# A change to a kernel

A Trainium2 kernel in raw Bass. Each change is traced through the code before it is run; then its result is given, and at the end why.

## The inputs

From the reference program:

~~~python
kernel_name = 'mk_vit_tower_d1_tok_img768_r4_a660a4'
~~~

The reference program's inputs, by name, type and shape:

~~~text
x: float32 [64, 3, 96, 96]
L0_tok_W: float32 [768, 192]
L0_attn_W_attn: float32 [576, 192]
L0_attn_b_attn: float32 [576]
L0_attn_W_o: float32 [192, 192]
L0_attn_b_o: float32 [192]
L0_ffn_router_w: float32 [8, 192]
L0_ffn_w1: float32 [8, 192, 768]
L0_ffn_b1: float32 [8, 768]
L0_ffn_w2: float32 [8, 768, 192]
L0_ffn_b2: float32 [8, 192]
~~~

## The kernel

This version passes the check below. Parts that the changes do not touch are left out, as marked.

~~~python
from contextlib import ExitStack
import numpy as np
import concourse.bass as bass
from concourse import mybir
F32 = mybir.dt.float32
F16 = mybir.dt.float16
BF16 = mybir.dt.bfloat16
U32 = mybir.dt.uint32
ALU = mybir.AluOpType
ACT = mybir.ActivationFunctionType
AX = mybir.AxisListType
B, CIN, IMG, PATCH = 64, 3, 96, 16
SIDE = IMG // PATCH
T = SIDE * SIDE
C, HEADS = 192, 12
HD = C // HEADS
E, F = 8, 768
DTOK = CIN * PATCH * PATCH
KT = DTOK // 128
TI = 3
TT = TI * T
NT = -(-B // TI)
HC = C // 2
HCP = 112
HH = HEADS // 2
GH = 3
NG = HEADS // GH
KEYS = GH * T
GC = GH * HD
VC = GC + GH
FC = F // 128
LAST = B * T - (NT - 1) * TT
TOPK = 2
ST_ = 128
NS = TOPK * B * T // ST_ + E - 1
ROW = C + 4
TOKEN, FIRST, GAP, SECOND = range(C, ROW)
SPARE = NS * ST_
S_X, S_W = 2.0 ** 8, 2.0 ** 10
S_XW = S_X * S_W
S_Q, S_V, S_P, S_G = 2.0 ** 6, 2.0 ** 8, 2.0 ** 12, 2.0 ** 6
EPS = 1e-5
PRODUCTS = [(0, 0), (0, 1), (1, 0)]
LAST_COLUMN = 2 * 127
LOADED = 8
CR = 2
def DONE(t):
    return t + 1 + CR
def FREE2(t):
    return t + 1
def FREE1(t):
    return t + CR
def build(nc, xt, wtok, wqkv, wo, wr, w1, w2, idf, idh, selq, causal, selv, hmask, vmask, vones, eid,
          before, tileno, tokens, real, empty, slots, yrows, out):
    ds = bass.ds
    ctx = ExitStack()
    with ctx:
        def sb(name, shape, dt=F32):
            return ctx.enter_context(nc.sbuf_tensor(name, shape, dt))
        def sem(name):
            return ctx.enter_context(nc.semaphore(name))
        H = sb("H", [TT, NT * C])
        XN = sb("XN", [HC + 1, NT * 4 * TT], F16)
        W1 = [sb(f"W1{p}", [HC + 1, E * 2 * F], F16) for p in "hl"]
        W2E = FC * C + C
        W2 = [sb(f"W2{p}", [128, E * W2E], F16) for p in "hl"]
        ST = sb("ST", [TT, NT * 6])
        MEAN = sb("MEAN", [TT, NT])
        VAR = sb("VAR", [TT, NT])
        DM = sb("DM", [TT, NT])
        SCALE = sb("SCALE", [128, 1])
        RS = sb("RS", [TT, NT])
        EPSV = sb("EPSV", [TT, 1])
        ONE = sb("ONE", [1, 128], F16)
        IDF = sb("IDF", [128, 128])
        IDH = sb("IDH", [128, 128], F16)
        SELQ = sb("SELQ", [T, TT], BF16)
        CAUS = sb("CAUS", [T, T], BF16)
        SELV = sb("SELV", [TT, TI * KEYS], F16)
        HM = sb("HM", [HC, HH * TT], F16)
        VM = sb("VM", [KEYS, C])
        VO = sb("VO", [KEYS, GH], F16)
        EID = sb("EID", [TT, E])
        WA = [sb(f"WA{p}", [HC + 1, 2 * 3 * C], F16) for p in "hl"]
        WO = [sb(f"WO{p}", [HC + 1, 2 * C], F16) for p in "hl"]
        WR = [sb(f"WR{p}", [HC, 2 * E], F16) for p in "hl"]
        WSTG = sb("WSTG", [128, 2 * F])
        REG = sb("REG", [128, max(6 * KT * TT, NT * ROW)])
        XW = KT * TT
        XHL = REG[:, 4 * XW:6 * XW].bitcast(F16)
        Y = [REG[0:TT, p * NT * C // 2:(p + 1) * NT * C // 2].bitcast(F16) for p in range(2)]
        RB = REG[0:TT, 0:NT * ROW]
        RBH = RB.bitcast(F16)
        KW = 2 * HH * TT
        KBR = sb("KBR", [128, 2 * KW])
        KB = [KBR[0:HC, p * KW:(p + 1) * KW].bitcast(F16) for p in range(2)]
        WT = [KBR[:, p * KT * C // 2:(p + 1) * KT * C // 2].bitcast(F16) for p in range(2)]
        cut = [0]
        def after(cols):
            cut[0] += cols
            return KBR[:, cut[0] - cols:cut[0]]
        XR = [after(C) for _ in range(2)]
        XM = [after(ROW - C) for _ in range(2)]
        YO = [after(C) for _ in range(2)]
        IDX = [after(1).bitcast(U32) for _ in range(2)]
        MATCH = [after(1) for _ in range(2)]
        GATE = [after(1) for _ in range(2)]
        BEFORE = after(64).bitcast(F16)[0:TT]
        ONES = after(64).bitcast(F16)[0:TT]
        TILENO, TOKENS, REAL = after(NS), after(NT)[0:TT], after(1)[0:TT]
        EXPF, EXPI = after(NS), after(NS).bitcast(mybir.dt.int32)
        PASSED = after(NS * (E - 1))
        CNTI = after(E).bitcast(mybir.dt.int32)
        CUM = [after(2 * E) for _ in range(2)]
        START = after(E)
        JUNK, JUNK2 = after(1), after(1)[0:1]
        DW = TI * (TT + T)
        PTR = sb("PTR", [128, 2 * NG * DW])
        PT = [PTR[0:KEYS, p * NG * DW:(p + 1) * NG * DW].bitcast(F16) for p in range(2)]
        SMALL = [(wtok, WT, 128, KT * C), (wqkv, WA, HC + 1, 6 * C), (wo, WO, HC + 1, 2 * C), (wr, WR, HC, 2 * E)]
        RAW, LANDED, at = [], [], 0
# ... lines 122 to 125 left out
        G = PTR[:, 0:2 * F]
        GP = [PTR[:, (2 + p) * F:(3 + p) * F].bitcast(F16) for p in range(2)]
        BATCHES, at = [], 0
# ... lines 129 to 133 left out
        XF = sb("XF", [TT, 2 * C])
        XP = sb("XP", [TT, 2 * 2 * C], F16)
        QM = [sb(f"QM{p}", [HC, 2 * 2 * DW], F16) for p in "hl"]
        KP = [sb(f"KP{p}", [HC, 2 * 2 * TT], F16) for p in "hl"]
        VP = [sb(f"VP{p}", [TT, 2 * C], F16) for p in "hl"]
        VB = [sb(f"VB{p}", [KEYS, 2 * TI * NG * VC], F16) for p in "hl"]
        LG = VB[0][:, 0:2 * NT * E].bitcast(F32)
        MX = sb("MX", [TT, 2 * HEADS])
        PR = sb("PR", [TT, 2 * HEADS * T])
        RD = sb("RD", [TT, 2 * HEADS])
        YF = sb("YF", [TT, 2 * C])
        YT = sb("YT", [HC + 1, 2 * 4 * ST_], F16)
        M8 = PR[:, 0:NT * E]
        I8 = PR[:, NT * E:2 * NT * E].bitcast(U32)
        OH = [WSTG[0:TT, n * NT * E:(n + 1) * NT * E] for n in range(2)]
        OWN = [WSTG[0:TT, (2 + n) * NT * E:(3 + n) * NT * E] for n in range(2)]
        SLOTS = WSTG[0:TT, 4 * NT * E:5 * NT * E]
        CHOSEN = WSTG[0:TT, 5 * NT * E:5 * NT * E + NT * E // 2].bitcast(F16)
        RT = PR[:, 2 * NT * E:2 * NT * E + 8 * NT]
        SLOTI = PR[:, 2 * NT * E + 8 * NT:2 * NT * E + 10 * NT].bitcast(U32)
        PSA = ctx.enter_context(nc.psum_tensor("PSA", [128, 8 * 512], F32))
        def bank(n, rows, cols, dt=F32):
            v = PSA[0:rows, n * 512:(n + 1) * 512]
            return (v.bitcast(dt) if dt != F32 else v)[:, 0:cols]
        const_in, consts_set = sem("const_in"), sem("consts_set")
        raw_in = [sem(f"raw_in{n}") for n in range(4)]
# ... lines 160 to 182 left out
        rank_mm, count, dispatched = sem("rank_mm"), sem("count"), sem("dispatched")
        rows_in = [sem(f"rows_in{n}") for n in range(2)]
        meta_in = [sem(f"meta_in{n}") for n in range(2)]
        match_done, gate_done, xr_mm, xt_done = sem("match_done"), sem("gate_done"), sem("xr_mm"), sem("xt_done")
        up_mm, gelu_done, gh_done, gl_done, down_mm, y_done = [sem(n) for n in ("up_mm", "gelu_done", "gh_done", "gl_done", "down_mm", "y_done")]
# ... lines 188 to 190 left out
        CONSTS = [(IDF, idf), (IDH, idh), (SELQ, selq), (CAUS, causal), (SELV, selv), (HM, hmask), (VM, vmask), (VO, vones), (EID, eid)]
        LATER = [(BEFORE, before), (TILENO, tileno), (TOKENS, tokens), (REAL, real)]
        ROUTED = 15
        FILLS = 12
        block = ctx.enter_context(nc.Block())
        def xs(slot, k):
            return REG[:, (2 * slot + k) * XW:(2 * slot + k + 1) * XW]
        def xhl(u, p):
            return XHL[:, (2 * u + p) * XW:(2 * u + p + 1) * XW]
        def htile(t):
            return H[:, ds(t * C, C)]
        def xn(t, p, c):
            return XN[:, ds(t * (4 * TT) + (2 * p + c) * TT, TT)]
        def diag(buf, u, n):
            return buf[:, u * n * DW:(u + 1) * n * DW].rearrange("p (b q) -> p b q", q=TT + T)[:, :, 0:T]
        def kbd(p, u):
            return KB[p][:, u * KW:(u + 1) * KW]
        def vbd(p, u):
            return VB[p][:, u * TI * NG * VC:(u + 1) * TI * NG * VC]
        def heads(ap):
            return ap.rearrange("p (h k) -> p h k", h=HEADS)
        def row_part(N, t, u, at, cols):
            return XP[:, u * 2 * C + at:u * 2 * C + at + cols] if N is N1 else RBH[:, ds(t * (2 * ROW) + at, cols)]
        PIECES = 2 * E
        N1_STEPS = (NT - 2) // 4
        W1_STEPS = PIECES // 2 - N1_STEPS
        W2_STEPS = (NT - 4) // 2 - W1_STEPS
        OP_STEPS = PIECES // 2 - W2_STEPS
        def w1_piece(work, i, u):
            at = (i * 2 + u) * F
            work(i * 2 + u, u, W1, at, WSTG[0:HC + 1, u * F:(u + 1) * F])
        def w2_piece(work, i, u):
            at = (i * 2 + u) * (W2E // 2)
            work(i * 2 + (u + PIECES), u, W2, at, WSTG[:, u * F:u * F + W2E // 2])
        @block.sync
        def _(sp):
            def patches(pair, slot):
                sp.dma_start(REG[:, slot * 2 * XW:(slot + 1) * 2 * XW].rearrange("p (t c) -> p t c", t=2),
                             xt[ds(pair * 2, 2), :, :].rearrange("t p c -> p t c")).then_inc(x_in[slot], 16)
            sp.dma_start(LANDED[0], wtok).then_inc(raw_in[0], 16)
            patches(0, 0)
            patches(1, 1)
            LOOPED = (NT // 2 - 3) // 2
            with sp.Fori(0, LOOPED) as i:
                for slot in range(2):
                    sp.wait_ge(xl_done, i * 4 + (2 * slot + 2 + CR))
                    patches(i * 2 + (2 + slot), slot)
            for n in range(1, len(SMALL)):
                sp.dma_start(LANDED[n], SMALL[n][0]).then_inc(raw_in[n], 16)
            for dst, src in CONSTS:
                sp.dma_start(dst[:, :], src).then_inc(const_in, 16)
            for pair in range(2 + 2 * LOOPED, NT // 2):
                sp.wait_ge(xl_done, 2 * (pair - 1) + CR)
                patches(pair, pair % 2)
            with sp.Fori(0, PIECES // 2) as i:
                for u in range(2):
                    sp.wait_ge(w_lo, i * 2 + (u + 1))
                    sp.dma_start(WSTG[0:HCP, u * F:(u + 1) * F], w1[:, ds((i * 2 + u) * F, F)]).then_inc(w_in[u], 16)
            with sp.Fori(0, PIECES // 2) as i:
                for u in range(2):
                    sp.wait_ge(w_lo, i * 2 + (PIECES + u + 1))
                    sp.dma_start(WSTG[:, u * F:u * F + W2E // 2], w2[:, ds((i * 2 + u) * (W2E // 2), W2E // 2)]).then_inc(w_in[u], 16)
            sp.dma_start(slots.rearrange("(p n) c -> p (n c)", p=ST_), empty.rearrange("(p n) c -> p (n c)", p=ST_)).then_inc(empty_in, 16)
            sp.wait_ge(s_mm, DONE(NT - 1))
            for dst, src in LATER:
                sp.dma_start(dst, src).then_inc(later_in, 16)
            sp.wait_ge(dispatched, 16 * TOPK * NT)
            sp.wait_ge(empty_in, 16)
            def load_rows(s, u, free):
                at = ds(s * ST_, ST_)
                if free:
                    sp.wait_ge(xr_mm, FREE2(s))
                sp.dma_start(XR[u], slots[at, 0:C]).then_inc(rows_in[u], 16)
                if free:
                    sp.wait_ge(gate_done, FREE2(s))
                sp.dma_start(XM[u], slots[at, C:ROW]).then_inc(meta_in[u], 16)
            load_rows(0, 0, False)
            load_rows(1, 1, False)
            with sp.Fori(0, (NS - 3) // 2) as i:
                for u in range(2):
                    load_rows(i * 2 + (2 + u), u, True)
            load_rows(NS - 1, 0, True)
            for u in range(2):
                sp.wait_ge(y_stored[u], 16 * ((NS + 1 - u) // 2))
            for n, (t, tiles, home) in enumerate(BATCHES):
                rows = yrows[t * TT * TOPK:min((t + tiles) * TT, B * T) * TOPK, :].rearrange("(t p k) c -> p t (k c)", t=tiles, k=TOPK)
                sp.dma_start(home.rearrange("p (t c) -> p t c", t=tiles), rows).then_inc(parts_in[n], 16)
            for n, (t, tiles, home) in enumerate(BATCHES):
                sp.wait_ge(summed, 2 * n + 2)
                sp.dma_start(out[t * TT:min((t + tiles) * TT, B * T), :].rearrange("(t p) c -> p t c", t=tiles),
                             H[0:home.shape[0], t * C:(t + tiles) * C].rearrange("p (t c) -> p t c", c=C)).then_inc(out_stored, 16)
            sp.wait_ge(out_stored, 16 * len(BATCHES))
        @block.gpsimd
        def _(gp):
            for s in (kbl_done, yl_done):
                gp.sem_inc(s, CR)
            fills = [(EPSV[:, :], EPS / S_X ** 2), (ONE[:, :], S_G), (SCALE[:, :], S_W), (XN[HC:HC + 1, :], 0.0),
                     (XN[HC:HC + 1, :].rearrange("p (t c) -> p t c", t=NT)[:, :, 0:2 * TT], S_X),
                     (YT[HC:HC + 1, :], 0.0), (YT[HC:HC + 1, :].rearrange("p (t c) -> p t c", t=2)[:, :, 0:2 * ST_], S_X)]
            fills += [(buf[p][:, :], 0.0) for buf in (QM, VB) for p in range(2)]
            for n, (dst, value) in enumerate(fills):
                if n:
                    gp.wait_ge(consts_set, n)
                nc.gpsimd.memset(dst, value).then_inc(consts_set, 1)
            gp.wait_ge(consts_set, len(fills))
            gp.wait_ge(const_in, 16 * len(CONSTS))
            nc.gpsimd.tensor_copy(VB[0][:, :].rearrange("p (n c) -> p n c", c=VC)[:, :, GC:VC],
                                  VO[:, :].unsqueeze(1).to_broadcast([KEYS, 2 * TI * NG, GH])).then_inc(consts_set, 1)
            gp.wait_ge(consts_set, FILLS)
            gp.wait_ge(small_lo, len(SMALL))
            nc.gpsimd.memset(PTR[:, :], 0.0).then_inc(pt_zero, 1)
            gp.sem_inc(w_lo, 2)
            def piece_low(n, u, to, at, raw):
                gp.wait_ge(w_hi, n + 1)
                nc.gpsimd.tensor_tensor(to[1][0:raw.shape[0], ds(at, raw.shape[1])], raw,
                                        to[0][0:raw.shape[0], ds(at, raw.shape[1])], ALU.subtract).then_inc(w_lo, 1)
            def keys_low(t, u):
                gp.wait_ge(kl_done, DONE(t))
                gp.wait_ge(s_mm, FREE2(t))
                nc.gpsimd.tensor_tensor(
                    kbd(1, u).rearrange("p (c h k) -> p c h k", c=2, h=HH),
                    KP[1][:, u * 2 * TT:(u + 1) * 2 * TT].rearrange("p (c k) -> p c k", c=2).unsqueeze(2).to_broadcast([HC, 2, HH, TT]),
                    HM[:, :].rearrange("p (h k) -> p h k", h=HH).unsqueeze(1).to_broadcast([HC, 2, HH, TT]),
                    ALU.mult).then_inc(kbl_done, 1)
            def y_low(t, u):
                gp.wait_ge(yh_done, t + 1)
                nc.gpsimd.tensor_tensor(Y[1][:, ds(t * C, C)], YF[:, u * C:(u + 1) * C], Y[0][:, ds(t * C, C)], ALU.subtract).then_inc(yl_done, 1)
            with gp.Fori(0, N1_STEPS) as i:
                for u in range(2):
                    w1_piece(piece_low, i, u)
            keys_low(0, 0)
            keys_low(1, 1)
            keys_low(2, 0)
            with gp.Fori(0, W1_STEPS) as i:
                for u in range(2):
                    t = i * 2 + (1 + u)
                    y_low(t - 1, u)
                    keys_low(t + 2, 1 - u)
                    w1_piece(piece_low, i + N1_STEPS, u)
            with gp.Fori(0, W2_STEPS) as i:
                for u in range(2):
                    t = i * 2 + (2 * W1_STEPS + 1 + u)
# ... lines 333 to 339 left out
            y_low(NT - 1, 1)
            with gp.Fori(0, OP_STEPS) as i:
                for u in range(2):
                    w2_piece(piece_low, i + W2_STEPS, u)
# ... lines 344 to 351 left out
            for t in range(NT):
                n = TT if t < NT - 1 else LAST
                for k in range(TOPK):
                    gp.indirect_dma_start(out=slots, out_offset=bass.IndirectOffsetOnAxis(ap=SLOTI[0:n, k * NT + t:k * NT + t + 1], axis=0),
                                          in_=RB[0:n, t * ROW:(t + 1) * ROW], in_offset=None).then_inc(dispatched, 16)
            def store_rows(s, u, first=False):
                if not first:
                    gp.wait_ge(store_turn, s)
                gp.wait_ge(y_done, DONE(s))
                nc.gpsimd.tensor_tensor(JUNK[0:1, :], CUM[0][0:1, 0:1], CUM[0][0:1, 0:1], ALU.add).then_inc(store_turn, 1)
                gp.indirect_dma_start(out=yrows, out_offset=bass.IndirectOffsetOnAxis(ap=IDX[u], axis=0),
                                      in_=YO[u], in_offset=None).then_inc(y_stored[u], 16)
            store_rows(0, 0, True)
            with gp.Fori(0, (NS - 1) // 2) as i:
                for v in (1, 2):
                    store_rows(i * 2 + v, v % 2)
        @block.scalar
        def _(act):
            for s in (xh_done, h_done, N1[1], N1[4], qh_done, kh_done, vh_done, p_done, pth_done, yt_done, N2[1], N2[4], gelu_done, gh_done):
                act.sem_inc(s, CR)
            def small_hi_part(n):
                act.wait_ge(raw_in[n], 16)
                nc.scalar.activation(SMALL[n][1][0][:, :], RAW[n], ACT.Copy, scale=S_W).then_inc(small_hi, 1)
            small_hi_part(0)
            def patch_hi(t, u, slot, k, landed):
                act.wait_ge(x_in[slot], landed)
                act.wait_ge(emb_mm, FREE2(t))
                nc.scalar.activation(xhl(u, 0), xs(slot, k), ACT.Copy, scale=S_X).then_inc(xh_done, 1)
            def h_out(t, u):
                act.wait_ge(emb_mm, DONE(t))
                nc.scalar.activation(htile(t), bank(u, TT, C), ACT.Copy, scale=1 / S_XW).then_inc(h_done, 1)
            patch_hi(0, 0, 0, 0, 16)
            with act.Fori(0, (NT - 2) // 4) as i:
                for v in range(4):
                    t, ahead = i * 4 + v, v + 1
                    patch_hi(t + 1, ahead % 2, ahead // 2 % 2, ahead % 2, i * 16 + (16 if ahead < 4 else 32))
                    h_out(t, v % 2)
            patch_hi(NT - 1, 1, 0, 1, 16 * (NT // 4 + 1))
# ... lines 390 to 393 left out
            def deviation(mv, done):
                act.wait_ge(mv, 6)
                nc.scalar.activation(RS[:, :], VAR[:, :], ACT.Sqrt, bias=EPSV[:, 0:1], scale=1 / (C * S_X ** 2)).then_inc(done, 1)
            def norm_hi(N, t, u):
                act.wait_ge(N[0], DONE(t))
                act.wait_ge(N[3], FREE2(t))
                nc.scalar.activation(row_part(N, t, u, 0, C), XF[:, u * C:(u + 1) * C], ACT.Copy).then_inc(N[1], 1)
            def norm_out(N, t, u):
                act.wait_ge(N[3], DONE(t))
                if N is N1:
                    nc.scalar.activation(XN[0:HC, ds(t * (4 * TT), 4 * TT)], bank(2 + u, HC, 4 * TT, F16), ACT.Copy).then_inc(N[4], 1)
                else:
                    act.wait_ge(r_mm, FREE2(t))
                    nc.scalar.activation(YT[0:HC, u * 4 * ST_:(u + 1) * 4 * ST_].rearrange("p (n q) -> p n q", q=ST_)[:, :, 0:TT],
                                         bank(2 + u, HC, 4 * TT, F16).rearrange("p (n q) -> p n q", q=TT), ACT.Copy).then_inc(N[4], 1)
            def piece_hi(n, u, to, at, raw):
                act.wait_ge(w_in[u], (n - u) * 8 + 16)
                nc.scalar.activation(raw, raw, ACT.Copy, scale=S_W).then_inc(w_scaled, 1)
                act.wait_ge(w_scaled, n + 1)
                nc.scalar.activation(to[0][0:raw.shape[0], ds(at, raw.shape[1])], raw, ACT.Copy).then_inc(w_hi, 1)
            def norm(N, pieces):
                norm_hi(N, 0, 0)
                with act.Fori(0, N1_STEPS) as i:
                    for v in range(4):
                        norm_hi(N, i * 4 + (v + 1), (v + 1) % 2)
                        norm_out(N, i * 4 + v, v % 2)
                        if pieces and v % 2:
                            w1_piece(piece_hi, i, v // 2)
                norm_hi(N, NT - 1, 1)
                norm_out(N, NT - 2, 0)
                norm_out(N, NT - 1, 1)
            act.wait_ge(consts_set, 1)
            deviation(mv_done, sd_done)
            norm(N1, True)
            def qkv_hi(t, u):
                act.wait_ge(qk_mm, DONE(t))
# ... lines 430 to 440 left out
            def exps(t, u):
                act.wait_ge(sub_done, DONE(t))
                pr = PR[:, u * HEADS * T:(u + 1) * HEADS * T]
                nc.scalar.activation(pr, pr, ACT.Exp, scale=HD ** -0.5 / S_Q ** 2).then_inc(p_done, 1)
            def y_hi(t, u):
                act.wait_ge(yf_done, DONE(t))
                nc.scalar.activation(Y[0][:, ds(t * C, C)], YF[:, u * C:(u + 1) * C], ACT.Copy).then_inc(yh_done, 1)
            def probs_hi(t, u):
                act.wait_ge(pt_mm, DONE(t))
                act.wait_ge(o_mm, FREE2(t))
                nc.scalar.activation(diag(PT[0], u, NG), bank(3, KEYS, NG * TT).rearrange("p (b q) -> p b q", q=T), ACT.Copy,
                                     scale=S_P).then_inc(pth_done, 1)
# ... lines 453 to 458 left out
            probs_hi(0, 0)
            with act.Fori(0, W1_STEPS) as i:
                for u in range(2):
                    t = i * 2 + (1 + u)
# ... lines 463 to 466 left out
                    w1_piece(piece_hi, i + N1_STEPS, u)
            with act.Fori(0, W2_STEPS) as i:
                for u in range(2):
                    t = i * 2 + (2 * W1_STEPS + 1 + u)
# ... lines 471 to 485 left out
            def y_out(t, u):
                    act.wait_ge(yt_mm, DONE(t))
                    act.wait_ge(op_mm, FREE2(t))
                    nc.scalar.activation(YT[0:HC, u * 4 * ST_:(u + 1) * 4 * ST_].rearrange("p (n q) -> p n q", q=ST_)[:, :, 0:TT],
                                         bank(u, HC, 4 * TT, F16).rearrange("p (n q) -> p n q", q=TT), ACT.Copy).then_inc(yt_done, 1)
            with act.Fori(0, OP_STEPS) as i:
                for v in range(4):
                    y_out(i * 4 + v, v % 2)
                    if v % 2:
                        w2_piece(piece_hi, i + W2_STEPS, v // 2)
            with act.Fori(0, (NT - 4 * OP_STEPS) // 4) as i:
                for v in range(4):
                    y_out(i * 4 + (4 * OP_STEPS + v), v % 2)
            for t in range(NT // 4 * 4, NT):
                y_out(t, t % 2)
            deviation(mv2_done, sd2_done)
            norm(N2, False)
            act.wait_ge(route, 3)
            nc.scalar.activation(RT[:, NT:2 * NT], RT[:, 0:NT], ACT.Exp, scale=1 / S_XW).then_inc(gap_exp, 1)
            nc.scalar.activation(JUNK2, EPSV[0:1, :], ACT.Gelu).then_inc(gap_exp, 1)
            def hidden(s, u):
                g = G[:, u * F:(u + 1) * F]
                act.wait_ge(up_mm, DONE(s))
                act.wait_ge(gl_done, FREE2(s))
                nc.scalar.activation(g.rearrange("p (h c) -> p h c", h=2),
                                     PSA[:, 2 * u * 512:(2 * u + 2) * 512].rearrange("p (h c) -> p h c", h=2)[:, :, 0:F // 2],
                                     ACT.Gelu, scale=1 / S_XW).then_inc(gelu_done, 1)
                act.wait_ge(gelu_done, DONE(s))
                act.wait_ge(down_mm, FREE2(s))
                nc.scalar.activation(GP[0][:, u * F:(u + 1) * F], g, ACT.Copy, scale=S_G).then_inc(gh_done, 1)
# ... lines 516 to 520 left out
        def _(dve):
# ... lines 522 to 524 left out
            def low(dst, src, scale, hi):
                return nc.vector.scalar_tensor_tensor(dst, src, scale, hi, ALU.mult, ALU.subtract)
            def small_lo_part(n):
                dve.wait_ge(small_hi, n + 1)
                low(SMALL[n][1][1][:, :], RAW[n], S_W, SMALL[n][1][0][:, :]).then_inc(small_lo, 1)
            small_lo_part(0)
            def patch_lo(t, u, slot, k):
                dve.wait_ge(xh_done, DONE(t))
                low(xhl(u, 1), xs(slot, k), S_X, xhl(u, 0)).then_inc(xl_done, 1)
            def stats(t, st):
                nc.vector.bn_stats(ST[:, ds(t * 6, 6)], htile(t)).then_inc(st, 1)
            def variances(st, mv):
                s = ST[:, :].rearrange("p (t c) -> p t c", c=6)
                dve.wait_ge(st, DONE(NT - 1))
                nc.vector.tensor_tensor(MEAN[:, :], s[:, :, 1], s[:, :, 4], ALU.add).then_inc(mv, 1)
                nc.vector.tensor_tensor(DM[:, :], s[:, :, 1], s[:, :, 4], ALU.subtract).then_inc(mv, 1)
                nc.vector.tensor_tensor(VAR[:, :], s[:, :, 2], s[:, :, 5], ALU.add).then_inc(mv, 1)
                dve.wait_ge(mv, 3)
                nc.vector.tensor_scalar(MEAN[:, :], MEAN[:, :], 0.5, None, ALU.mult).then_inc(mv, 1)
                nc.vector.scalar_tensor_tensor(DM[:, :], DM[:, :], 0.25 * C, DM[:, :], ALU.mult, ALU.mult).then_inc(mv, 1)
                dve.wait_ge(mv, 5)
                nc.vector.tensor_tensor(VAR[:, :], VAR[:, :], DM[:, :], ALU.add).then_inc(mv, 1)
# ... lines 547 to 560 left out
            def norm_row(N, t, u):
                dve.wait_ge(N[2], FREE2(t))
                nc.vector.tensor_scalar(XF[:, u * C:(u + 1) * C], htile(t), MEAN[:, ds(t, 1)], RS[:, ds(t, 1)],
                                        ALU.subtract, ALU.mult).then_inc(N[0], 1)
            def norm_lo(N, t, u):
                dve.wait_ge(N[1], DONE(t))
                nc.vector.tensor_tensor(row_part(N, t, u, C, C), XF[:, u * C:(u + 1) * C],
                                        row_part(N, t, u, 0, C), ALU.subtract).then_inc(N[2], 1)
            def norm(N, sd, rs):
                dve.wait_ge(sd, 1)
                nc.vector.reciprocal(RS[:, :], RS[:, :]).then_inc(rs, 1)
                dve.wait_ge(rs, 1)
                norm_row(N, 0, 0)
            norm(N1, sd_done, rs_done)
            with dve.Fori(0, (NT - 2) // 4) as i:
                for v in range(4):
                    norm_row(N1, i * 4 + (v + 1), (v + 1) % 2)
# ... lines 578 to 596 left out
            def shift(t, u):
                dve.wait_ge(s_mm, DONE(t))
                dve.wait_ge(sub_done, FREE2(t))
                mx = MX[:, u * HEADS:(u + 1) * HEADS]
                nc.vector.tensor_reduce(mx, heads(bank(2, TT, HEADS * T)), AX.X, ALU.max).then_inc(mx_done, 1)
                dve.wait_ge(mx_done, DONE(t))
                dve.wait_ge(pt_mm, FREE2(t))
                nc.vector.tensor_tensor(heads(PR[:, u * HEADS * T:(u + 1) * HEADS * T]), heads(bank(2, TT, HEADS * T)),
                                        mx.unsqueeze(2).to_broadcast([TT, HEADS, T]), ALU.subtract).then_inc(sub_done, 1)
            def values(t, u):
                dve.wait_ge(vr_mm, DONE(t))
                dve.wait_ge(o_mm, FREE2(t))
                for p, done in ((0, vbh_done), (1, vbl_done)):
                    nc.vector.tensor_tensor(
                        vbd(p, u).rearrange("p (b g c) -> p b g c", b=TI, g=NG)[:, :, :, 0:GC],
                        PSA[0:KEYS, 4 * 512:7 * 512].rearrange("p (b c) -> p b c", b=TI)[:, :, p * C:(p + 1) * C].rearrange("p b (g c) -> p b g c", g=NG),
                        VM[:, :].rearrange("p (g c) -> p g c", g=NG).unsqueeze(1).to_broadcast([KEYS, TI, NG, GC]),
                        ALU.mult).then_inc(done, 1)
            def probs_lo(t, u):
                dve.wait_ge(pth_done, DONE(t))
                low(diag(PT[1], u, NG), bank(3, KEYS, NG * TT).rearrange("p (b q) -> p b q", q=T), S_P, diag(PT[0], u, NG)).then_inc(ptl_done, 1)
            def outputs(t, u):
                dve.wait_ge(o_mm, DONE(t))
                o = bank(7, TT, NG * VC).rearrange("p (g c) -> p g c", g=NG)
                rd = RD[:, u * HEADS:(u + 1) * HEADS].rearrange("p (g h) -> p g h", g=NG)
                dve.wait_ge(yf_done, FREE2(t))
                nc.vector.reciprocal(rd, o[:, :, GC:VC]).then_inc(rd_done, 1)
                dve.wait_ge(rd_done, DONE(t))
                dve.wait_ge(yl_done, FREE2(t))
                nc.vector.tensor_tensor(
                    YF[:, u * C:(u + 1) * C].rearrange("p (g h d) -> p g h d", g=NG, h=GH),
                    o[:, :, 0:GC].rearrange("p g (h d) -> p g h d", h=GH),
                    rd.unsqueeze(3).to_broadcast([TT, NG, GH, HD]), ALU.mult).then_inc(yf_done, 1)
# ... lines 630 to 636 left out
            probs_lo(0, 0)
            with dve.Fori(0, (NT - 4) // 2) as i:
                for u in range(2):
                    t = i * 2 + (1 + u)
# ... lines 641 to 659 left out
            def residual(t, u):
                dve.wait_ge(op_mm, DONE(t))
                nc.vector.scalar_tensor_tensor(htile(t), bank(2 + u, TT, C), 1 / S_XW, htile(t), ALU.mult, ALU.add).then_inc(h2_done, 1)
            residual(0, 0)
            with dve.Fori(0, (NT - 2) // 4) as i:
                for v in range(4):
                    t = i * 4 + (1 + v)
# ... lines 667 to 676 left out
            def logits(t, u):
                dve.wait_ge(r_mm, DONE(t))
                nc.vector.tensor_copy(LG[:, ds(t * E, E)], bank(4 + u, TT, E)).then_inc(lg_done, 1)
            norm_row(N2, 1, 1)
            norm_lo(N2, 0, 0)
            norm_row(N2, 2, 0)
            norm_lo(N2, 1, 1)
            with dve.Fori(0, (NT - 4) // 6) as i:
                for v in range(6):
                    t = i * 6 + (2 + v)
# ... lines 687 to 715 left out
            def routed(n):
                dve.wait_ge(route, n)
# ... lines 718 to 722 left out
            last = CHOSEN[:, (NT - 1) * E:NT * E]
            nc.vector.tensor_scalar(last, last, REAL[:, 0:1], None, ALU.mult).then_inc(route, 1)
            carry = RB.rearrange("p (t c) -> p t c", c=ROW)
            dve.wait_ge(gap_exp, 1)
            nc.vector.tensor_scalar(col[4], col[1], 1.0, S_G * S_W, ALU.add, ALU.mult).then_inc(route, 1)
# ... lines 728 to 737 left out
            dve.wait_ge(ones_set, 3)
            nc.vector.tensor_scalar(CNTI, bank(7, ST_, E), float(ST_ - 1), None, ALU.add).then_inc(count, 1)
            dve.wait_ge(count, 1)
            nc.vector.tensor_scalar(CNTI, CNTI, 7, None, ALU.logical_shift_right).then_inc(count, 1)
            dve.wait_ge(count, 2)
            nc.vector.tensor_copy(CUM[0][:, E:2 * E], CNTI).then_inc(count, 1)
# ... lines 744 to 748 left out
            cum = CUM[1]
            nc.vector.tensor_scalar(START, cum[:, E - 1:2 * E - 1], float(ST_), None, ALU.mult).then_inc(count, 1)
            passed = PASSED.rearrange("p (s e) -> p s e", e=E - 1)
            nc.vector.tensor_tensor(passed, TILENO.unsqueeze(2).to_broadcast([ST_, NS, E - 1]),
                                    cum[:, E:2 * E - 1].unsqueeze(1).to_broadcast([ST_, NS, E - 1]), ALU.is_ge).then_inc(count, 1)
            dve.wait_ge(count, 7)
            nc.vector.tensor_tensor(SLOTS.rearrange("p (t e) -> p t e", e=E), bank(6, TT, NT * E).rearrange("p (t e) -> p t e", e=E),
# ... lines 756 to 765 left out
            nc.vector.tensor_copy(EXPI, EXPF).then_inc(count, 1)
            def rows_out(s, u):
                dve.wait_ge(xr_mm, DONE(s))
                dve.wait_ge(up_mm, FREE2(s))
                nc.vector.tensor_copy(YT[0:HC, u * 4 * ST_:(u + 1) * 4 * ST_], bank(6 + u, HC, 4 * ST_, F16)).then_inc(xt_done, 1)
            def hidden_lo(s, u):
                dve.wait_ge(gh_done, DONE(s))
                g = slice(u * F, (u + 1) * F)
                low(GP[1][:, g], G[:, g], S_G, GP[0][:, g]).then_inc(gl_done, 1)
            def gates(s, u, landed, stored=None):
                dve.wait_ge(meta_in[u], landed)
                if stored is not None:
                    dve.wait_ge(y_stored[u], stored)
                nc.vector.tensor_tensor(MATCH[u], XM[u][:, 1:2], EXPF[:, ds(s, 1)], ALU.is_equal).then_inc(match_done, 1)
                dve.wait_ge(match_done, 2 * s + 1)
                nc.vector.tensor_tensor(IDX[u], XM[u][:, 0:1], MATCH[u], ALU.subtract).then_inc(match_done, 1)
                nc.vector.scalar_tensor_tensor(GATE[u], MATCH[u], XM[u][:, 2:3], XM[u][:, 3:4], ALU.mult, ALU.add).then_inc(gate_done, 1)
            def gated(s, u):
                dve.wait_ge(down_mm, DONE(s))
                dve.wait_ge(gate_done, DONE(s))
                dve.wait_ge(match_done, 2 * s + 2)
                nc.vector.tensor_scalar(YO[u], bank(4 + u, ST_, C), GATE[u][:, 0:1], None, ALU.mult).then_inc(y_done, 1)
            dve.wait_ge(count, 15)
            rows_out(0, 0)
            gates(0, 0, 16)
            rows_out(1, 1)
            hidden_lo(0, 0)
            def step(s, u, landed, stored=None):
                rows_out(s + 2, u)
                hidden_lo(s + 1, 1 - u)
                gated(s, u)
                gates(s + 1, 1 - u, landed, stored)
            step(0, 0, 16)
            with dve.Fori(0, (NS - 3) // 2) as i:
                for v in (1, 2):
                    step(i * 2 + v, v % 2, i * 16 + 32, i * 16 + 16)
            hidden_lo(NS - 1, 0)
            gated(NS - 2, 1)
            gates(NS - 1, 0, 16 * (NS // 2 + 1), 16 * (NS // 2))
            gated(NS - 1, 0)
            for n, (t, tiles, home) in enumerate(BATCHES):
                dve.wait_ge(parts_in[n], 16)
                part = home.rearrange("p (t k c) -> p t k c", t=tiles, k=TOPK)
                for k in range(TOPK):
                    if k:
                        dve.wait_ge(summed, 2 * n + 1)
                    h = H[0:home.shape[0], t * C:(t + tiles) * C].rearrange("p (t c) -> p t c", c=C)
                    nc.vector.tensor_tensor(h, h, part[:, :, k, :], ALU.add).then_inc(summed, 1)
        @block.tensor
        def _(pe):
            for s in (emb_mm, N1[3], qk_mm, v_mm, s_mm, pt_mm, vr_mm, o_mm, yt_mm, op_mm, N2[3], r_mm, up_mm, down_mm, xr_mm):
                pe.sem_inc(s, CR)
            def embed(t, u):
                pe.wait_ge(xl_done, DONE(t))
                pe.wait_ge(h_done, FREE2(t))
                n = 0
                for k in range(KT):
                    for a, b in PRODUCTS:
                        ins = nc.tensor.matmul(bank(u, TT, C), xhl(u, a)[:, k * TT:(k + 1) * TT], WT[b][:, k * C:(k + 1) * C],
                                               start=n == 0, stop=n == 3 * KT - 1)
                        n += 1
                ins.then_inc(emb_mm, 1)
            pe.wait_ge(small_lo, 1)
            with pe.Fori(0, NT // 2) as i:
                for u in range(2):
                    embed(i * 2 + u, u)
            def norm_transpose(N, t, u):
                pe.wait_ge(N[2], DONE(t))
                pe.wait_ge(N[4], FREE2(t))
                for p in range(2):
                    for c in range(2):
                        n = 2 * p + c
                        ins = nc.tensor.transpose(bank(2 + u, HC, 4 * TT, F16)[:, n * TT:(n + 1) * TT],
                                                  row_part(N, t, u, n * HC, HC), IDH[0:TT, 0:TT])
                ins.then_inc(N[3], 1)
            pe.wait_ge(const_in, 16 * len(CONSTS))
            with pe.Fori(0, NT // 2) as i:
                for u in range(2):
                    norm_transpose(N1, i * 2 + u, u)
# ... lines 845 to 863 left out
            def scores(t, u):
# ... lines 865 to 867 left out
                pe.wait_ge(sub_done, FREE1(t))
                nc.tensor.matmul(bank(2, TT, HEADS * T), SELQ[:, :], CAUS[:, :].unsqueeze(1).to_broadcast([T, HEADS, T]), start=True, stop=False)
                for c in range(2):
                    for b in range(TI):
                        for p, q in PRODUCTS:
                            at = (2 * u + c) * DW + b * TT
                            keys = kbd(q, u).rearrange("p (c h k) -> p c h k", c=2, h=HH)[:, c, :, b * T:(b + 1) * T]
                            ins = nc.tensor.matmul(bank(2, TT, HEADS * T)[:, c * HH * T:(c + 1) * HH * T], QM[p][:, at:at + TT], keys,
                                                   start=False, stop=(c, b, p) == (1, TI - 1, 1))
                ins.then_inc(s_mm, 1)
            def transpose_probs(t, u):
                pe.wait_ge(p_done, DONE(t))
                pe.wait_ge(ptl_done, FREE1(t))
                for g in range(NG):
                    at = u * HEADS * T + g * KEYS
                    ins = nc.tensor.transpose(bank(3, KEYS, NG * TT)[:, g * TT:(g + 1) * TT], PR[:, at:at + KEYS], IDF[0:TT, 0:TT])
                ins.then_inc(pt_mm, 1)
            def spread_values(t, u):
                pe.wait_ge(vl_done, DONE(t))
                pe.wait_ge(vbl_done, FREE1(t))
                for b in range(TI):
                    for p in range(2):
                        ins = nc.tensor.matmul(bank(4 + b, KEYS, 2 * C)[:, p * C:(p + 1) * C], SELV[:, b * KEYS:(b + 1) * KEYS],
                                               VP[p][:, u * C:(u + 1) * C], start=True, stop=True)
                ins.then_inc(vr_mm, 1)
            def outputs(t, u):
# ... lines 894 to 915 left out
            transpose_probs(0, 0)
            with pe.Fori(0, (NT - 4) // 2) as i:
                for u in range(2):
                    t = i * 2 + (1 + u)
# ... lines 920 to 938 left out
            def transpose_y(t, u):
                pe.wait_ge(yl_done, DONE(t))
                pe.wait_ge(yt_done, FREE2(t))
                for p in range(2):
                    for c in range(2):
                        n = 2 * p + c
                        ins = nc.tensor.transpose(bank(u, HC, 4 * TT, F16)[:, n * TT:(n + 1) * TT], Y[p][:, ds(t * C + c * HC, HC)], IDH[0:TT, 0:TT])
                ins.then_inc(yt_mm, 1)
            def project(t, u):
                pe.wait_ge(yt_done, DONE(t))
                pe.wait_ge(h2_done, FREE2(t))
                n = 0
                for c in range(2):
                    for a, b in PRODUCTS:
                        at = u * 4 * ST_ + (2 * a + c) * ST_
                        ins = nc.tensor.matmul(bank(2 + u, TT, C), YT[:, at:at + TT], WO[b][:, c * C:(c + 1) * C], start=n == 0, stop=n == 5)
                        n += 1
                ins.then_inc(op_mm, 1)
            pe.wait_ge(ptl_done, DONE(NT - 1))
            pe.wait_ge(vl_done, DONE(NT - 1))
            transpose_y(0, 0)
            with pe.Fori(0, (NT - 2) // 4) as i:
                for v in range(4):
                    transpose_y(i * 4 + (v + 1), (v + 1) % 2)
# ... lines 963 to 966 left out
            def router(t, u):
                pe.wait_ge(N2[4], DONE(t))
                pe.wait_ge(lg_done, FREE2(t))
                n = 0
                for c in range(2):
                    for a, b in PRODUCTS:
                        at = u * 4 * ST_ + (2 * a + c) * ST_
                        ins = nc.tensor.matmul(bank(4 + u, TT, E), YT[0:HC, at:at + TT], WR[b][:, c * E:(c + 1) * E], start=n == 0, stop=n == 5)
                        n += 1
                ins.then_inc(r_mm, 1)
            pe.wait_ge(h2_done, DONE(NT - 1))
            norm_transpose(N2, 0, 0)
            with pe.Fori(0, (NT - 2) // 4) as i:
                for v in range(4):
                    norm_transpose(N2, i * 4 + (v + 1), (v + 1) % 2)
# ... lines 982 to 987 left out
            pe.wait_ge(later_in, 16 * len(LATER))
            nc.tensor.matmul(bank(6, TT, NT * E), BEFORE[:, 0:TT], CHOSEN, start=True, stop=False)
            for d in range(1, NT):
                nc.tensor.matmul(bank(6, TT, NT * E)[:, d * E:NT * E], ONES[:, 0:TT], CHOSEN[:, 0:(NT - d) * E], start=False, stop=d == NT - 1)
            for t in range(NT):
                ins = nc.tensor.matmul(bank(7, ST_, E), ONES, CHOSEN[:, t * E:(t + 1) * E], start=t == 0, stop=t == NT - 1)
            ins.then_inc(rank_mm, 1)
            def transpose_rows(s, u, landed):
                pe.wait_ge(rows_in[u], landed)
                pe.wait_ge(xt_done, FREE2(s))
                x = XR[u].bitcast(F16)
                for n in range(4):
                    ins = nc.tensor.transpose(bank(6 + u, HC, 4 * ST_, F16)[:, n * ST_:(n + 1) * ST_], x[:, n * HC:(n + 1) * HC], IDH[:, :])
                ins.then_inc(xr_mm, 1)
            def w1_at(e, f):
                return {(p, c): W1[p][:, ds(e * (2 * F) + (c * F + f * 128), 128)] for p in range(2) for c in range(2)}
            def w2_at(e, f):
                if f == FC:
                    return [W2[p][0:1, ds(e * W2E + FC * C, C)] for p in range(2)]
                return [W2[p][:, ds(e * W2E + f * C, C)] for p in range(2)]
            def address(ap, skip):
                start = nc.lookup_mloc(ap.tensor).addr + skip
                nc.lower_val(ap.offset * 2 + start, [mybir.EngineType.PE])
            def up_addresses(e, f):
                for ap in w1_at(e, f).values():
                    address(ap, LAST_COLUMN)
            def down_addresses(e, f):
                for ap in w2_at(e, f):
                    address(ap, 0)
            def up(s, u, e):
                pe.wait_ge(xt_done, DONE(s))
                pe.wait_ge(gelu_done, FREE2(s))
                for f in range(FC):
                    w = f % (FC // 2) * ST_
                    weights = w1_at(e, f)
                    k = 0
                    for c in range(2):
                        for a, b in PRODUCTS:
                            at = u * 4 * ST_ + (2 * b + c) * ST_
                            ins = nc.tensor.matmul(bank(2 * u + f // (FC // 2), 128, FC // 2 * ST_)[:, w:w + ST_],
                                                   weights[a, c], YT[:, at:at + ST_], start=k == 0, stop=k == 5)
                            k += 1
                    down_addresses(e, f)
                down_addresses(e, FC)
                ins.then_inc(up_mm, 1)
            def down(s, u, e, ahead):
                pe.wait_ge(gl_done, DONE(s))
                pe.wait_ge(y_done, FREE2(s))
                for f in range(FC):
                    weights = w2_at(e, f)
                    for a, b in PRODUCTS:
                        at = (u * FC + f) * ST_
                        nc.tensor.matmul(bank(4 + u, ST_, C), GP[a][:, at:at + ST_], weights[b],
                                         start=(f, a, b) == (0, 0, 0), stop=False)
                    if ahead is not None:
                        up_addresses(ahead, f)
                for p in range(2):
                    ins = nc.tensor.matmul(bank(4 + u, ST_, C), ONE[:, :], w2_at(e, FC)[p], start=False, stop=p == 1)
                ins.then_inc(down_mm, 1)
            def experts(s, n):
                return nc.values_load_multi_w_load_instructions(EXPI[0:1, ds(s, n)], [mybir.EngineType.PE],
                                                                min_val=0, max_val=E - 1,
                                                                skip_runtime_bounds_check_because="the table counts E - 1 comparisons")[1]
            pe.wait_ge(count, 15)
            pe.wait_ge(route, ROUTED)
            transpose_rows(0, 0, 16)
            transpose_rows(1, 1, 16)
            expert = {}
            def load_experts(s):
                n = min(LOADED, NS - s)
                expert.update(zip(range(s, s + n), experts(s, n)))
            load_experts(0)
            for f in range(FC):
                up_addresses(expert[0], f)
            up(0, 0, expert[0])
            for s in range(NS):
                u = s % 2
                if s + 2 in range(LOADED, NS, LOADED):
                    load_experts(s + 2)
                if s + 1 < NS:
                    if s == 0:
                        for f in range(FC):
                            up_addresses(expert[1], f)
                    up(s + 1, 1 - u, expert[s + 1])
                if s + 2 < NS:
                    transpose_rows(s + 2, u, 16 * ((s + 2) // 2 + 1))
                down(s, u, expert[s], expert[s + 2] if s + 2 < NS else None)
def kernel(**inputs):
    import ml_dtypes
    import concourse.bacc as bacc
    from concourse.bass_utils import run_bass_kernel_spmd
    def arr(name):
        return np.asarray(inputs[name])
    def ones_row(w, bias):
        cols = w.shape[1]
        r = np.zeros((HCP, 2, cols), w.dtype)
        r[0:HC] = w.reshape(2, HC, cols).transpose(1, 0, 2)
        r[HC, 1] = bias
        return r.reshape(HCP, 2 * cols)
    x = arr("x").reshape(B, CIN, SIDE, PATCH, SIDE, PATCH).transpose(0, 2, 4, 3, 5, 1).reshape(B * T, DTOK)
    xp = np.zeros((NT * TT, DTOK), x.dtype)
    xp[0:B * T] = x
    w1 = arr("L0_ffn_w1")
    w1p = np.stack([ones_row(w1[e], arr("L0_ffn_b1")[e]) for e in range(E)], 1)
    w2 = arr("L0_ffn_w2")
    w2p = np.zeros((128, E, FC + 1, C), w2.dtype)
    w2p[:, :, 0:FC] = w2.reshape(E, FC, 128, C).transpose(2, 0, 1, 3)
    w2p[0, :, FC] = arr("L0_ffn_b2")
    key = np.arange(KEYS)
    ch = np.arange(C)
    tok = np.arange(TT)
    data = {
        "xt": xp.reshape(NT, TT, KT, 128).transpose(0, 3, 2, 1).reshape(NT, 128, KT * TT),
        "wtok": arr("L0_tok_W").reshape(KT, 128, C).transpose(1, 0, 2).reshape(128, KT * C),
        "wqkv": ones_row(arr("L0_attn_W_attn").T, arr("L0_attn_b_attn")),
        "wo": ones_row(arr("L0_attn_W_o").T, arr("L0_attn_b_o")),
        "wr": arr("L0_ffn_router_w").T.reshape(2, HC, E).transpose(1, 0, 2).reshape(HC, 2 * E),
        "w1": w1p.reshape(HCP, E * 2 * F),
        "w2": w2p.reshape(128, E * (FC + 1) * C),
        "idf": np.eye(128, dtype=np.float32),
        "idh": np.eye(128, dtype=np.float16),
        "selq": (np.arange(T)[:, None] == tok[None, :] % T).astype(ml_dtypes.bfloat16),
        "causal": np.where(np.arange(T)[:, None] >= np.arange(T)[None, :], 0.0, -1e30).astype(ml_dtypes.bfloat16),
        "selv": np.stack([tok[:, None] == b * T + key[None, :] % T for b in range(TI)], 1).reshape(TT, TI * KEYS).astype(np.float16),
        "hmask": np.repeat(np.arange(HC)[:, None] // HD == np.arange(HH)[None, :], TT, 1).astype(np.float16),
        "vmask": (key[:, None] // T == ch[None, :] // HD % GH).astype(np.float32),
        "vones": (key[:, None] // T == np.arange(GH)[None, :]).astype(np.float16),
        "before": (tok[:, None] < np.arange(128)[None, :]).astype(np.float16),
        "tileno": np.tile(np.arange(NS), (ST_, 1)).astype(np.float32),
        "tokens": (2 * (np.arange(NT)[None, :] * TT + tok[:, None]) + 1).astype(np.float32),
        "real": (tok[:, None] < LAST).astype(np.float32),
        "empty": np.concatenate([np.zeros((NS * ST_, C)), TOPK * B * T + np.arange(NS * ST_)[:, None], -np.ones((NS * ST_, 1)), np.zeros((NS * ST_, 2))], 1).astype(np.float32),
        "eid": np.tile(np.arange(E), (TT, 1)).astype(np.float32),
    }
    nc = bacc.Bacc("TRN2", target_bir_lowering=False, num_devices=1)
    arrays, args = {}, []
    for name in ("eid", "before", "tileno", "tokens", "real", "empty"):
        data[name] = data.pop(name)
    for name, a in data.items():
        arrays[name] = np.ascontiguousarray(a)
        args.append(nc.dram_tensor(name, a.shape, mybir.dt.from_np(a.dtype), kind="ExternalInput").ap())
    args.append(nc.dram_tensor("slots", (NS * ST_, ROW), F32, kind="Internal").ap())
    args.append(nc.dram_tensor("yrows", (TOPK * B * T + SPARE, C), F32, kind="Internal").ap())
    args.append(nc.dram_tensor("out", (B * T, C), F32, kind="ExternalOutput").ap())
    build(nc, *args)
    r = run_bass_kernel_spmd(nc, [arrays], core_ids=[0])
    return np.asarray(r.results[0]["out"]).reshape(B, T, C)
~~~

## The check

Each version is built for the chip and then run in the instruction-level simulator with its race detector on. The run must end, and the outputs must be finite and agree with the reference within bounds. A version can fail by a data race, a semaphore race, a deadlock, NaN or inf, wrong values, a read of memory that it has not written, or a refusal by the build. The simulator fills memory that was never written with NaN and refuses most reads of bytes that still belong to an earlier tile.

## Change 1, to the kernel above

~~~diff
--- before.py
+++ after.py
@@ -790,19 +790,24 @@
             gates(0, 0, 16)
             rows_out(1, 1)
             hidden_lo(0, 0)
+            rows_out(2, 0)
+            hidden_lo(1, 1)
+            rows_out(3, 1)
             def step(s, u, landed, stored=None):
-                rows_out(s + 2, u)
-                hidden_lo(s + 1, 1 - u)
                 gated(s, u)
                 gates(s + 1, 1 - u, landed, stored)
+                hidden_lo(s + 2, u)
+                rows_out(s + 4, u)
             step(0, 0, 16)
-            with dve.Fori(0, (NS - 3) // 2) as i:
+            with dve.Fori(0, (NS - 5) // 2) as i:
                 for v in (1, 2):
                     step(i * 2 + v, v % 2, i * 16 + 32, i * 16 + 16)
-            hidden_lo(NS - 1, 0)
-            gated(NS - 2, 1)
-            gates(NS - 1, 0, 16 * (NS // 2 + 1), 16 * (NS // 2))
-            gated(NS - 1, 0)
+            for s in range(NS - 4, NS):
+                gated(s, s % 2)
+                if s + 1 < NS:
+                    gates(s + 1, 1 - s % 2, 16 * ((s + 1) // 2 + 1), 16 * ((s + 1) // 2))
+                if s + 2 < NS:
+                    hidden_lo(s + 2, s % 2)
             for n, (t, tiles, home) in enumerate(BATCHES):
                 dve.wait_ge(parts_in[n], 16)
                 part = home.rearrange("p (t k c) -> p t k c", t=tiles, k=TOPK)
@@ -1014,7 +1019,7 @@
             def down_addresses(e, f):
                 for ap in w2_at(e, f):
                     address(ap, 0)
-            def up(s, u, e):
+            def up(s, u, e, below):
                 pe.wait_ge(xt_done, DONE(s))
                 pe.wait_ge(gelu_done, FREE2(s))
                 for f in range(FC):
@@ -1027,8 +1032,10 @@
                             ins = nc.tensor.matmul(bank(2 * u + f // (FC // 2), 128, FC // 2 * ST_)[:, w:w + ST_],
                                                    weights[a, c], YT[:, at:at + ST_], start=k == 0, stop=k == 5)
                             k += 1
-                    down_addresses(e, f)
-                down_addresses(e, FC)
+                    if below is not None:
+                        down_addresses(below, f)
+                if below is not None:
+                    down_addresses(below, FC)
                 ins.then_inc(up_mm, 1)
             def down(s, u, e, ahead):
                 pe.wait_ge(gl_done, DONE(s))
@@ -1057,21 +1064,22 @@
                 n = min(LOADED, NS - s)
                 expert.update(zip(range(s, s + n), experts(s, n)))
             load_experts(0)
+            for s in range(2):
+                for f in range(FC):
+                    up_addresses(expert[s], f)
+                up(s, s, expert[s], None)
+                transpose_rows(s + 2, s, 32)
             for f in range(FC):
-                up_addresses(expert[0], f)
-            up(0, 0, expert[0])
+                up_addresses(expert[2], f)
             for s in range(NS):
                 u = s % 2
-                if s + 2 in range(LOADED, NS, LOADED):
-                    load_experts(s + 2)
-                if s + 1 < NS:
-                    if s == 0:
-                        for f in range(FC):
-                            up_addresses(expert[1], f)
-                    up(s + 1, 1 - u, expert[s + 1])
+                if s + 3 in range(LOADED, NS, LOADED):
+                    load_experts(s + 3)
                 if s + 2 < NS:
-                    transpose_rows(s + 2, u, 16 * ((s + 2) // 2 + 1))
-                down(s, u, expert[s], expert[s + 2] if s + 2 < NS else None)
+                    up(s + 2, u, expert[s + 2], expert[s])
+                if s + 4 < NS:
+                    transpose_rows(s + 4, u, 16 * ((s + 4) // 2 + 1))
+                down(s, u, expert[s], expert[s + 3] if s + 3 < NS else None)
 def kernel(**inputs):
     import ml_dtypes
     import concourse.bacc as bacc
~~~

### Trace

1. The hunks in order.
- DVE expert phase: the prologue gains `rows_out(2, 0)`, `hidden_lo(1, 1)`, `rows_out(3, 1)`. `step` becomes gated(s), gates(s+1), hidden_lo(s+2), rows_out(s+4). The loop runs `(NS - 5) // 2` trips and a Python tail covers NS-4..NS-1. Touches YT, banks 4-7, G, GP, GATE, IDX, YO, and xr_mm, up_mm, xt_done, gh_done, gl_done, down_mm, y_done, gate_done.
- `up` gains `below`; `down_addresses` is called for `below`, or not at all when it is None.
- PE prologue: up(0), transpose_rows(2, 0, 32), up(1), transpose_rows(3, 1, 32), `up_addresses(expert[2])`. The loop issues up(s+2), transpose_rows(s+4), down(s) with `ahead` = expert[s+3]; experts load at s+3.

2. Numbers. T = 36, B*T = 2304, NS = 2*2304 // 128 + 7 = 43. DONE(t) = t+3, FREE2(t) = t+1. With the preset of CR = 2, a semaphore reads t+3 once item t is done, so FREE2(t) means item t-2 is done. The visible presets cover up_mm, down_mm, xr_mm, gelu_done and gh_done. The DVE presets (lines 522 to 524) and the ACT loop that calls `hidden` (lines 516 to 520) are left out; the consumers' DONE waits on xt_done, gl_done, y_done and gate_done imply the same counting.

3. DVE counts. The loop has 19 trips, giving s = 1..38 after step(0). Last step s = 38: gated(38), gates(39, 1, landed 18*16+32 = 320, stored 304), hidden_lo(40), rows_out(42). Slot 1 tile 39 is its 20th load, 320, and its 19 earlier stores give 304. The tail has s = 39..42: gates(40, 0, 336, 320), gates(41, 1, 336, 320), gates(42, 0, 352, 336), hidden_lo(41, 1), hidden_lo(42, 0). Each of rows_out, hidden_lo, gates and gated covers 0..42 once in rising order, so each semaphore's value still names the tile.

4. PE counts. up covers 0, 1, then s+2 = 2..42. transpose_rows covers 0..3, then 4..42, with landed 16*(t//2+1): 32 for tiles 2 and 3, 48 for tile 4, 352 for tile 42. Experts load when s+3 is 8, 16, ..., 40, before `expert[s + 3]` is used in down(s); the last batch is min(8, 3) = 3. Every dictionary key exists when it is read.

5. Deadlock in the prologue? PE order: T0 T1 U0 T2 U1 T3 | U2 T4 D0 | U3 T5 D1. DVE order: R0 g0 R1 L0 R2 L1 R3 | G0 g1 L2 R4.
- U0 waits `xt_done, DONE(0)`, given by R0, which needs only T0.
- T2 waits rows_in[0] at 32. SP's `load_rows(2, 0)` first waits `xr_mm, FREE2(2)` = 3 (T0), issues the rows, then waits `gate_done, FREE2(2)` = 3 (g0, early on DVE).
- T3 needs load_rows(3): `xr_mm` at 4 (T1), and SP is past the g0 wait. The rows DMA of tile 3 comes before its `gate_done` wait at 4.
- L0 needs hidden(0), which needs U0. R2 needs T2 and U0. L1 needs hidden(1), which needs U1, ahead of T3 on PE. R3 needs T3 and U1.
Every wait points at something earlier; the prologue drains.

6. Deadlock in the steady state? SP holds rows of tile t behind `gate_done` for gates(t-3), from load t-1. T(s+4) thus needs g(s+1), and it stands before D(s) on PE. On DVE, g(s+1) stands after G(s), and `gated` begins with `dve.wait_ge(down_mm, DONE(s))`. The suspicion: a cycle at s = 0.

7. Running s = 0 by hand.
- SP in load_rows(3, 1): issues XR[1], then `sp.wait_ge(gate_done, FREE2(s))` with s = 3, value 4. gate_done is 2 + 1 = 3 after gates(0); 4 needs gates(1). The passing code's `gated` waits `gate_done, DONE(s)`, which confirms that gates(s) brings it to s+3.
- SP cannot issue load_rows(4, 0) until then, so rows_in[0] stays at 32.
- PE issues U2 (xt_done at 5 from R2, gelu_done at 3), then `transpose_rows(4, 0, 48)`, whose first line is `pe.wait_ge(rows_in[u], landed)`. It stops at 32 < 48. D0 lies behind it, so down_mm stays at 2.
- DVE finishes R3 and enters `step(0, 0, 16)`: `gated(0, 0)` waits down_mm at 3. `gates(1, 1, ...)` lies behind it.
The cycle: SP waits gates(1), gates(1) is behind gated(0), gated(0) waits down(0), down(0) is behind transpose_rows(4), which waits the row load of tile 4, which is behind SP's wait.

8. Does another increment break it? In the printed lines gate_done is raised only by `gates`, rows_in only by `load_rows`, down_mm only by `down` and its preset. A check against the passing code: there PE ran U1, T2, D0, and T2's rows sit behind no gate wait at all; T3 in trip 1 needs only g0, and T4 in trip 2 needs g1, which follows G0 and D0 of trip 0. Generally T(s+2) needed g(s-1), after D(s-2). The change moves the transpose two tiles earlier, so T(s+4) needs g(s+1), after D(s), which now follows it. A larger gate_done preset would release SP, but then `gated`'s DONE wait would not name its own gates in the passing code.

9. A race before the stall? The accesses that execute by then:
- T2 and T3 write banks 6 and 7 after `xt_done, FREE2` at 3 and 4, that is R0 and R1 read them.
- R2 and R3 overwrite YT halves after `up_mm, FREE2` at 3 and 4, so U0 and U1 have read them.
- U2 writes banks 0-1 after `gelu_done, FREE2(2)`, the Gelu of tile 0.
- hidden(2) writes G half 0 after `gl_done, FREE2(2)`, then stops at `down_mm, FREE2(2)` = 3 before touching GP[0].
- XR reloads follow `xr_mm, FREE2`; rows_in[0] cannot pass 32 early, since the third load is never issued.
Each is ordered by its quoted wait.

10. The address helpers. `down_addresses` is now reached with expert[s] inside up(s+2), for s up to 40; down(41) and down(42) get none ahead of time. These calls only lower address values; the matmul operands still come from `w2_at(e, f)` and `w1_at(e, f)`. More expert values are live at once on PE. The Trainium skill does not say what the register limit is, so a refusal at build is possible but not shown by any printed line.

11. Weighing. Counts and indices agree, and the accesses before the stall are guarded. The cycle of step 7 holds on every schedule, on the first trip of the expert loop, using printed lines only. A register refusal at build would come earlier but is only a possibility. The forecast is a deadlock with SP on gate_done at 4, PE on rows_in[0] at 48 and DVE on down_mm at 3.

Verdict before the run: it deadlocks (chance of passing: 2 in 100).

### Result

The version deadlocked.

~~~text
DeadlockException: Deadlock detected!
simulate(): machine quiescent with 7 timeline(s) still parked — deadlock:
  Core 0: DVE waits for PE, PE waits for SP, SP waits for DVE.
  The program has branches, so an instruction said to be still to come may never run.
  Core 0: DVE is stuck at I-2382 (EventSemaphore, just before kernel.py:787): down_mm (Sem190) is 2 and must be >= 3. PE I-4475 (Matmult, kernel.py:1052) would add 1, but comes 37 instructions after I-4353, where PE is stuck; 42 more instructions would add to it.
  Core 0: PE is stuck at I-4353 (EventSemaphore, just before kernel.py:1005): rows_in0 (Sem178) is 32 and must be >= 48. SP I-186 (DMACopy, kernel.py:263) adds 16 on each pass of its loop, and SP is stuck in that loop at I-13348; 1 more instruction would add to it.
  Core 0: SP is stuck at I-13348 (FusedRegOps, just before kernel.py:266): gate_done (Sem183) is 3 and must be >= 4. DVE I-2388 (TensorScalarPtr, kernel.py:782) would add 1, but comes 4 instructions after I-2382, where DVE is stuck; 5 more instructions would add to it.
  Core 0: PL is stuck at I-662 (TensorTensor, kernel.py:361): y_done (Sem191) is 2 and must be >= 3. DVE I-2383 (TensorScalarPtr, kernel.py:787) would add 1, but comes 1 instruction after I-2382, where DVE is stuck; 6 more instructions would add to it.
  Core 0: ACT is stuck at I-1407 (Activation, kernel.py:515): down_mm (Sem190) is 2 and must be >= 3. PE I-4475 (Matmult, kernel.py:1052) would add 1, but comes 37 instructions after I-4353, where PE is stuck; 42 more instructions would add to it.
~~~

## Trying a fix

Step 7 found this cycle: DVE at down_mm 2 of 3 is `gated(0, 0)`, PE at rows_in0 32 of 48 is `transpose_rows(4, 0, 48)`, and SP at gate_done 3 of 4 is tile 3's `XM` wait. A repair must issue `down(s)` before `transpose_rows(s + 4)`.

~~~diff
--- before.py
+++ after.py
@@ -1078,7 +1078,7 @@
                 if s + 2 < NS:
                     up(s + 2, u, expert[s + 2], expert[s])
+                down(s, u, expert[s], expert[s + 3] if s + 3 < NS else None)
                 if s + 4 < NS:
                     transpose_rows(s + 4, u, 16 * ((s + 4) // 2 + 1))
-                down(s, u, expert[s], expert[s + 3] if s + 3 < NS else None)
 def kernel(**inputs):
     import ml_dtypes
~~~

With `down(s)` first, `gated(s)` and `gates(s + 1)` can run, SP loads tile s + 4, and the transpose then feeds `rows_out(s + 4)`, still ahead of `up(s + 4)`. `up` stays two tiles ahead and all counts remain. Address values are lowered in the same order. The remaining risk is a later fault hidden by the stall, chiefly in the left-out ACT loop, but its printed waits fit the new order. Chance of passing: 90 in 100.

The patched version passed the check.

The run confirms that the reordered PE loop drains and gives right values; the patched version was not run on a chip. The patch cures the cycle and keeps `up` two tiles ahead, but gives up issuing the tile s + 4 transposes before `down(s)`. "A repair must issue `down(s)` before `transpose_rows(s + 4)`" is too strong: letting SP issue tile 4's rows ahead of tile 3's `XM` wait would also break the cycle.

## Why change 1 failed

The rule comes from the code: each engine passes its waits in program order, so a wait holds everything behind it, also work for another tile or buffer. The passing kernel has the same `load_rows`, but there `down(0)` followed only the transposes of tiles 0 to 2, whose rows stand behind no gate wait. A chip would hang too (not run): the waits cannot be met on any schedule, a cause the Trainium skill page "Debugging Trainium Hangs" lists.

The trace in hindsight. Step 7 decided it, and its values hold. Step 2 inferred the gate_done preset, whose lines are left out, from the printed `DONE` waits; the message's gate_done of 3 and y_done of 2 bear out a preset of 2. Step 9 assumed the order of the left-out ACT loop; ACT stuck on down_mm fits hidden(2). Step 10's doubt about registers is settled: the kernel built and ran, and the patched version passed with the same address helpers. No race was reported before the stall.

To carry over. When a change deepens a software pipeline by moving a consumer earlier on one engine, retrace the loader's queue as well: list every wait that stands before the load now needed, including waits for a different buffer, and check that none depends on work placed behind the moved consumer.
